# A change to a kernel

A Trainium2 kernel in raw Bass. Each change is traced through the code before it is run; then its result is given, and at the end why.

## The inputs

From the reference program:

~~~python
kernel_name = 'mk_recurrent_d1_jaxref_r8_0afde5'
~~~

The reference program's inputs, by name, type and shape:

~~~text
L0_attn_x: float32 [32, 256, 128]
L0_attn_ln1_w: float32 [128]
L0_attn_ln1_b: float32 [128]
L0_attn_ln2_w: float32 [128]
L0_attn_ln2_b: float32 [128]
L0_attn_time_decay: float32 [128]
L0_attn_time_first: float32 [128]
L0_attn_tmk: float32 [128]
L0_attn_tmv: float32 [128]
L0_attn_tmr: float32 [128]
L0_attn_att_kw: float32 [128, 128]
L0_attn_att_vw: float32 [128, 128]
L0_attn_att_rw: float32 [128, 128]
L0_attn_att_ow: float32 [128, 128]
L0_attn_f_tmk: float32 [128]
L0_attn_f_tmr: float32 [128]
L0_attn_f_kw: float32 [512, 128]
L0_attn_f_rw: float32 [128, 128]
L0_attn_f_vw: float32 [128, 512]
L0_ffn_gate_w: float32 [8, 128]
L0_ffn_shared_gate: float32 [256, 128]
L0_ffn_shared_up: float32 [256, 128]
L0_ffn_shared_down: float32 [128, 256]
L0_ffn_r_gate: float32 [8, 256, 128]
L0_ffn_r_up: float32 [8, 256, 128]
L0_ffn_r_down: float32 [8, 128, 256]
~~~

## The kernel

This version passes the check below. Parts that the changes do not touch are left out, as marked.

~~~python
import concourse.bass as bass
from concourse import mybir
from contextlib import ExitStack
BATCH, SEQ, CH = 32, 256, 128
TOKENS = BATCH * SEQ
P = 128
CHUNK = 512
BPC = CHUNK // SEQ
TPC = CHUNK // P
CHUNKS = TOKENS // CHUNK
TILES = TOKENS // P
FFN = 512
# ... lines 13 to 31 left out
def plan():
    steps = [[[] for _ in range(8)] for _ in range(CHUNKS + 2)]
    shared = [("S", m, q) for m in range(EARLY) for q in range(2)] + [("D", EARLY - 1, 0)]
    for k in range(8):
        steps[0][k].append(shared.pop(0))
    for i in range(1, E_STEP):
        for k in (0, 2, 4, 6):
            steps[i][k].append(shared.pop(0))
    steps[E_STEP][0] += shared
    slots = [("E", n) for n in range(-2, XTILES + 2)]
    steps[E_STEP][0] += slots[:2]
    slots = slots[2:]
    width = 9
    for n, slot in enumerate(slots):
        place = n * 8 * width // len(slots)
        steps[E_STEP + place // 8][place % 8].append(slot)
    late = [("S", m, q) for m in range(EARLY, LATE) for q in range(2)] + [("D", LATE - 1, 0)]
    for k, item in zip((0, 1, 2, 3, 4), late):
        steps[CHUNKS][k].append(item)
    for c in range(6):
# ... lines 52 to 58 stand in the diff
    f32, i32 = mybir.dt.float32, mybir.dt.int32
    ALU, ACT, AX = mybir.AluOpType, mybir.ActivationFunctionType, mybir.AxisListType
    xs_dram = nc.dram_tensor("tokens_by_expert", [XTILES * P, XROW], f32, kind="Internal").ap()
    routed_dram = nc.dram_tensor("routed_out", [TOKENS, CH], f32, kind="Internal").ap()
    ctx = ExitStack()
    with ctx:
        def sb(name, width, dt=f32):
            return ctx.enter_context(nc.sbuf_tensor(name, [P, width], dt))
        def sem(name):
            return ctx.enter_context(nc.semaphore(name))
        def bank(name):
            return ctx.enter_context(nc.psum_tensor(name, [P, CHUNK], f32))
        XN = sb("xn", TILES * XROW)
# ... lines 72 to 75 left out
        FKW = sb("fkw", FFN)
# ... lines 77 to 85 left out
        XI = [sb(f"xi{u}", CHUNK) for u in range(4)]
        BS = [sb(f"bs{u}", TPC * 6) for u in range(2)]
        MV = sb("mv", TILES * 2)
        NM, VE, RS, NB, V2 = (sb(n, TILES) for n in ("nm", "ve", "rs", "nb", "v2"))
        MX, POSF, SC = sb("mx", TILES), sb("posf", TILES), sb("sc", TILES)
        RT = sb("rt", 8 * EXPERTS)
        Z1, D1 = sb("z1", CHUNK), sb("d1", CHUNK)
        H1 = sb("h1", BPC * (SEQ + 1))
        XK, XV, XR = sb("xk", CHUNK), sb("xv", CHUNK), sb("xr", CHUNK)
        PP, E1, E2, EV = (sb(n, BPC * (SEQ + 1)) for n in ("pp", "e1", "e2", "ev"))
        BA = sb("bb_aa", 2 * BPC * (SEQ + 1))
        BB, AA = (BA[:, k * BPC * (SEQ + 1):(k + 1) * BPC * (SEQ + 1)] for k in range(2))
        DN, TV = sb("den_num", 2 * CHUNK), sb("tanh_d_and_value", 2 * CHUNK)
        (DEN, NUM), (TT, N2) = ((t[:, 0:CHUNK], t[:, CHUNK:2 * CHUNK]) for t in (DN, TV))
# ... lines 100 to 106 stand in the diff
        TF, UU = sb("tf", CHUNK), D2
        RK = sb("rk", 2 * CHUNK)
        KK = sb("kk", FQ * CHUNK)
        CAND, OH, CUM = (KK[:, k * TILES * EXPERTS:(k + 1) * TILES * EXPERTS] for k in range(3))
        TG = [sb(f"tg{q}", CHUNK) for q in range(EQ)]
        HS = [sb(f"hs{u}", EQ * CHUNK) for u in range(2)]
        XS = [sb(f"xs{u}", XROW) for u in range(NXS)]
        EW = [sb(f"ew{u}", EXW) for u in range(NEW)]
        XH = [sb(f"xh{u}", P + CH) for u in range(NXH)]
        PX = [sb(f"px{u}", EF) for u in range(2)]
        HX = [sb(f"hx{u}", EF) for u in range(NHX)]
        RR = [EW[u][:, 0:CHUNK] for u in range(4)]
# ... lines 119 to 124 stand in the diff
        s_w = sem("vectors_constants_router_loaded")
        s_wa = sem("attention_and_shared_weights_loaded")
        s_fill = sem("xs_dram_filled")
        s_pad = sem("pad_row_made")
        s_init = sem("constants_made")
        s_tok = sem("token_numbers_written")
        s_half = sem("output_weights_halved")
        s_settled = sem("settled")
        s_xi = [sem(f"x_loaded{u}") for u in range(4)]
        s_bn, s_mv, s_nm, s_ve = sem("x_partial_stats"), sem("x_stats"), sem("x_minus_mean"), sem("x_var_eps")
        s_rs, s_nb = sem("x_rstd"), sem("x_minus_mean_rstd")
        s_xn, s_xnt, s_xt = sem("xn_made"), sem("xn_transposed"), sem("xt_made")
        s_v2, s_r2 = sem("xn_variance"), sem("r2")
# ... lines 138 to 148 left out
        s_att, s_x2, s_bn2, s_mv2 = sem("att_out"), sem("x2"), sem("x2_partial_stats"), sem("x2_stats")
        s_sm2, s_rs2, s_z2, s_z2t = sem("x2_var_eps"), sem("x2_rstd"), sem("z2"), sem("z2_transposed")
        s_nm2, s_nb2 = sem("x2_minus_mean"), sem("x2_minus_mean_rstd")
        s_h2, s_d2, s_mix2 = sem("h2"), sem("d2"), sem("mixed2")
        s_fr, s_tf, s_fk, s_rk, s_kk = sem("fr"), sem("tanh_fr"), sem("fk"), sem("relu_fk"), sem("kk")
        s_kv, s_u, s_s = sem("kv"), sem("u"), sem("s")
# ... lines 155 to 168 left out
        def tiles(ap):
            return ap.rearrange("p (j c) -> p j c", j=TPC)
# ... lines 171 to 178 left out
        def part(t, c, w):
            return t[:, c * w:(c + 1) * w]
        rows_of_xn = XN[:, :].rearrange("p (n c) -> p n c", c=XROW)
        def xn(c):
            return rows_of_xn[:, c * TPC:(c + 1) * TPC, 0:CH]
# ... lines 184 to 188 left out
        def rows(dram, c):
            return dram[c * CHUNK:(c + 1) * CHUNK, :].rearrange("(j p) c -> p j c", p=P)
# ... lines 191 to 207 left out
        def _(sp):
            def load_x(c):
                if c >= 4:
                    sp.wait_ge(s_xn, c - 3)
                sp.dma_start(tiles(XI[c % 4][:, :]), rows(x, c)).then_inc(s_xi[c % 4], 16)
# ... lines 213 to 241 left out
            def load_final_x(c):
# ... lines 243 to 246 left out
                sp.dma_start(tiles(XI[c % 4][:, :]), rows(x, c)).then_inc(s_fx[c % 4], 16)
            def load_final_routed(c):
                if c >= 4:
                    sp.wait_ge(s_fy, c - 3)
                sp.dma_start(tiles(RR[c % 4]), rows(routed_dram, c)).then_inc(s_fr_in[c % 4], 16)
            def store(c):
                sp.wait_ge(s_fo, c + 1)
                sp.dma_start(rows(out, c), xn(c)).then_inc(s_out[c % 4], 16)
# ... lines 255 to 271 left out
        def _(pe):
            def first_transpose(c):
# ... lines 274 to 277 left out
                for j in range(TPC):
                    last = nc.tensor.transpose(part(b, j, P), xn_tile(c * TPC + j), ident)
                last.then_inc(s_xnt, 1)
            def logits(c):
# ... lines 282 to 285 left out
                for j in range(TPC):
                    t = c * TPC + j
                    last = nc.tensor.matmul(part(FBA[g % 2], t % GT, EXPERTS), part(XT, t, P), GW[:, :],
                                            start=True, stop=True)
                last.then_inc(s_lg, 1)
            def routing_prefix():
                pe.wait_ge(s_rt, RT_COUNTED)
                nc.tensor.matmul(FB[:, 0:EXPERTS], CST[:, K_TRI:K_TRI + P], RT[:, 0:EXPERTS], start=True, stop=True)
                nc.tensor.matmul(FB[:, EXPERTS:2 * EXPERTS], CST[:, K_ONE:K_ONE + P], RT[:, 0:EXPERTS],
                                 start=True, stop=True).then_inc(s_rm, 1)
            def z1_transpose(c):
# ... lines 297 to 299 left out
                for j in range(TPC):
                    last = nc.tensor.transpose(part(BK, j, P), part(Z1, j, P), ident)
                last.then_inc(s_z1t, 1)
            def key_value(c):
                pe.wait_ge(s_mix, 3 * c + 1)
                nc.tensor.matmul(BK[:, :], part(ATT, 0, CH), XK[:, :], start=True, stop=True).then_inc(s_k, 1)
                pe.wait_ge(s_mix, 3 * c + 2)
                if c > 0:
                    pe.wait_ge(s_n2, c)
                    pe.wait_ge(s_ev, c)
                else:
                    pe.wait_ge(s_xt, CHUNKS)
                nc.tensor.matmul(BV[:, :], part(ATT, 1, CH), XV[:, :], start=True, stop=True).then_inc(s_v, 1)
# ... lines 313 to 319 stand in the diff
                    pe.wait_ge(s_rt, RT_CHOSEN - 2)
                nc.tensor.matmul(FA[:, :], part(ATT, 2, CH), XR[:, :], start=True, stop=True).then_inc(s_r, 1)
# ... lines 322 to 328 stand in the diff
                    last = nc.tensor.matmul(part(FB, j, CH), part(RW, j, P), part(ATT, 3, CH), start=True, stop=True)
                last.then_inc(s_att, 1)
            def z2_transpose(c):
                pe.wait_ge(s_z2, TPC * c + TPC)
                for j in range(TPC):
                    last = nc.tensor.transpose(part(FB, j, P), part(Z2, j, P), ident)
                last.then_inc(s_z2t, 1)
            def ffn_receptance(c):
                pe.wait_ge(s_mix2, 2 * c + 1)
                for j in range(TPC):
                    last = nc.tensor.matmul(part(FB, j, CH), part(XR2, j, P), part(ATT, 4, CH), start=True, stop=True)
                last.then_inc(s_fr, 1)
            def ffn_key(c, q):
                if q == 0:
                    pe.wait_ge(s_mix2, 2 * c + 2)
# ... lines 344 to 352 stand in the diff
                    pe.wait_ge(s_u, c)
                for q in range(FQ):
                    pe.wait_ge(s_kk, 4 * c + 1 + q)
                    for j in range(TPC):
                        last = nc.tensor.matmul(part(BO, j, CH), KK[:, q * CHUNK + j * P:q * CHUNK + (j + 1) * P],
                                                part(FVW, q, CH), start=(q + j == 0), stop=(q + j == FQ + TPC - 2))
                last.then_inc(s_kv, 1)
            def shared_down(m):
                pe.wait_ge(s_hs, 2 * m + 2)
                b, h = ring(5 * (m + 1) + 2), HS[m % 2]
                for j in range(TPC):
                    for q in range(EQ):
                        last = nc.tensor.matmul(part(b, j, CH), h[:, q * CHUNK + j * P:q * CHUNK + (j + 1) * P],
                                                part(SDN, q, CH), start=(q == 0), stop=(q == EQ - 1))
                last.then_inc(s_sd, 1)
            def shared_part(m, q):
                if q == 0:
# ... lines 370 to 374 left out
                    elif m == 0:
# ... lines 376 to 378 left out
                nc.tensor.matmul(ring(5 * m + 3 * q)[:, :], part(SUP, q, P), part(XT, m, CHUNK), start=True, stop=True)\
# ... lines 380 to 382 left out
                elif m > 0:
                    pe.wait_ge(s_tg, 2 * m)
                nc.tensor.matmul(ring(5 * m + 3 * q + 1)[:, :], part(SUP, EQ + q, P), part(XT, m, CHUNK),
# ... lines 386 to 388 left out
            def expert_slot(n):
# ... lines 390 to 392 left out
                if 0 <= n < XTILES:
# ... lines 394 to 398 left out
                    for q in range(2 * EQ):
                        last = nc.tensor.matmul(part(GU[n % 2], q, P), part(w, q, P), xt[:, 0:P],
# ... lines 401 to 409 left out
                if n >= 2:
                    pe.wait_ge(s_hx, n - 1)
                    w, h = EW[(n - 2) % NEW], HX[(n - 2) % NHX]
                    for q in range(EQ):
                        last = nc.tensor.matmul(BX[:, P:P + CH], part(h, q, P), part(w, 2 * EQ + q, CH),
                                                start=(q == 0), stop=(q == EQ - 1))
                    last.then_inc(s_dn, 1)
            def fill(i, k):
                for kind, n, q in [(item + (0,))[:3] for item in PLAN[i][k]]:
                    if kind == "S":
                        shared_part(n, q)
                    elif kind == "D":
                        shared_down(n)
                    elif kind == "E":
                        expert_slot(n)
            def step(i):
                C, P1 = 0 < i <= CHUNKS, i + 1 < CHUNKS
# ... lines 427 to 436 stand in the diff
                if P1:
                    receptance(i + 1)
                fill(i, 2)
                if i == 0:
# ... lines 441 to 459 stand in the diff
                if c > 0:
                    logits(c - 1)
                if c == 9:
                    z1_transpose(0)
            logits(CHUNKS - 1)
            pe.wait_ge(s_wa, 16 * 5)
            pe.wait_ge(s_half, 1)
            key_value(0)
            receptance(0)
            for i in range(CHUNKS + 2):
                step(i)
        @block.scalar
        def _(act):
            for dst, src, s in ((VEC[:, 0:NVEC], vecs, s_w), (CST[:, :], cst, s_w), (GW[:, :], gate_w, s_w),
                                (ATT[:, :], att_w, s_wa), (SUP[:, :], sh_up, s_wa), (SDN[:, :], sh_dn, s_wa),
                                (FKW[:, :], f_kw, s_wa), (FVW[:, :], f_vw, s_wa)):
                act.dma_start(dst, src).then_inc(s, 16)
            def first_xn(c):
                act.wait_ge(s_nb, c + 1)
                for j in range(TPC):
                    t = c * TPC + j
                    last = nc.scalar.activation(xn_tile(t), part(XI[c % 4], j, P), ACT.Identity,
                                                bias=NB[:, t:t + 1], scale=RS[:, t:t + 1])
                last.then_inc(s_xn, 1)
            def first_xt(c):
                act.wait_ge(s_xnt, c + 1)
                nc.scalar.activation(part(XT, c, CHUNK), (BO, BV)[c % 2][:, :], ACT.Copy).then_inc(s_xt, 1)
# ... lines 487 to 499 left out
            def make_h1(c):
# ... lines 501 to 503 left out
                nc.scalar.activation(now(H1), batches(BK[:, :]), ACT.Identity, bias=vec(V_B1), scale=vec(V_G1))\
# ... lines 505 to 515 left out
            def receptance(c):
                act.wait_ge(s_r, c + 1)
                if c > 1:
                    act.wait_ge(s_tn, c - 1)
                nc.scalar.activation(TR[c % 2][:, :], FA[:, :], ACT.Tanh, scale=0.5).then_inc(s_tr, 1)
            def inverse_of_den(c):
                act.wait_ge(s_num, c + 1)
                if c > 0:
                    act.wait_ge(s_rw, c)
                nc.scalar.activation(LQ[:, :], DEN, ACT.Ln, bias=CST[:, K_ONE:K_ONE + 1]).then_inc(s_lq, 1)
                act.wait_ge(s_lq, c + 1)
                nc.scalar.activation(LQ[:, :], LQ[:, :], ACT.Exp, scale=-1.0).then_inc(s_iq, 1)
            def make_z2(c):
                act.wait_ge(s_nb2, c + 1)
# ... lines 530 to 536 stand in the diff
                act.wait_ge(s_z2t, c + 1)
                if c > 0:
                    act.wait_ge(s_mix2, 2 * c)
                nc.scalar.activation(now(H2), batches(FB[:, :]), ACT.Identity, bias=vec(V_B2), scale=vec(V_G2))\
                  .then_inc(s_h2, 1)
            def ffn_tanh(c):
                act.wait_ge(s_fr, c + 1)
                if c > 0:
                    act.wait_ge(s_u, c)
                nc.scalar.activation(TF[:, :], FB[:, :], ACT.Tanh, scale=0.5).then_inc(s_tf, 1)
            def ffn_relu(c, q):
# ... lines 548 to 554 stand in the diff
                    act.wait_ge(s_kv, c)
                elif q == 0:
                    act.wait_ge(s_rt, RT_DONE)
                nc.scalar.activation(part(KK, q, CHUNK), part(RK, q % 2, CHUNK), ACT.Square).then_inc(s_kk, 1)
            def shared_out(m):
                act.wait_ge(s_sd, m + 1)
                nc.scalar.activation(part(XT, m, CHUNK), ring(5 * (m + 1) + 2)[:, :], ACT.Copy).then_inc(s_sh, 1)
            def shared_part(m, q):
                act.wait_ge(s_sg, 2 * m + q + 1)
                if m > 0:
                    act.wait_ge(s_hs, 2 * m + q - 1)
                nc.scalar.activation(TG[q][:, :], ring(5 * m + 3 * q)[:, :], ACT.Silu).then_inc(s_tg, 1)
                if q == 0 and m not in (0, EARLY):
                    shared_out(m - 1)
            def scale_rows(n):
                act.wait_ge(s_xs[n % NXS], 16 * (n // NXS + 1))
                xs = XS[n % NXS]
                nc.scalar.activation(xs[:, 0:CH], xs[:, 0:CH], ACT.Identity, scale=xs[:, CH + 1:CH + 2])\
# ... lines 573 to 590 left out
            def final_part(c):
                if c < CHUNKS:
                    act.wait_ge(s_fy, c + 1)
                    nc.scalar.activation(part(XT, c, CHUNK), part(XT, c, CHUNK), ACT.Silu).then_inc(s_fw, 1)
            def fill(i, k):
                for kind, n, q in [(item + (0,))[:3] for item in PLAN[i][k]]:
                    if kind == "S":
                        shared_part(n, q)
                    elif kind == "D":
                        shared_out(n)
                    elif kind == "E":
                        expert_slot(n)
                    elif kind == "Z":
# ... lines 604 to 614 stand in the diff
                    scores()
                if i <= CHUNKS:
                    nc.scalar.preload_act_table_set("silu_and_others")
# ... lines 618 to 651 stand in the diff
            for c in range(CHUNKS):
                first_xn(c)
                if c > 0:
                    first_xt(c - 1)
                if c == 5:
                    second_rstd(0, GT, 0)
                    act.wait_ge(s_wa, 16 * 5)
                    nc.scalar.activation(part(ATT, 3, CH), part(ATT, 3, CH), ACT.Copy, scale=0.5).then_inc(s_half, 1)
                if c == 10:
                    act.wait_ge(s_init, 3)
                    make_h1(0)
            first_xt(CHUNKS - 1)
            second_rstd(GT, TILES, 1)
# ... lines 665 to 667 left out
        def _(pool):
# ... lines 669 to 681 left out
            def first(c):
# ... lines 683 to 686 left out
                nc.gpsimd.tensor_scalar(VE[:, a:b], var, EPS, None, ALU.add).then_inc(s_ve, 1)
                nc.gpsimd.tensor_scalar(NM[:, a:b], mean, -1.0, None, ALU.mult).then_inc(s_nm, 1)
# ... lines 689 to 692 left out
                nc.gpsimd.tensor_tensor(NB[:, a:b], NM[:, a:b], RS[:, a:b], ALU.mult).then_inc(s_nb, 1)
            def second_variance(a, b, n):
                mean, var = stats(MV, a, b)
                nc.gpsimd.tensor_tensor(V2[:, a:b], RS[:, a:b], var, ALU.mult).then_inc(s_v2, 1)
                pool.wait_ge(s_v2, 3 * n + 1)
                nc.gpsimd.tensor_tensor(V2[:, a:b], V2[:, a:b], RS[:, a:b], ALU.mult).then_inc(s_v2, 1)
                pool.wait_ge(s_v2, 3 * n + 2)
                nc.gpsimd.tensor_scalar(V2[:, a:b], V2[:, a:b], EPS, None, ALU.add).then_inc(s_v2, 1)
# ... lines 701 to 705 left out
            def rstd_of_x2(c):
                mean, var = stats(MV2, 0, TPC)
                pool.wait_ge(s_mv2, TPC * (c + 1))
                if c > 0:
                    pool.wait_ge(s_z2, TPC * c)
                settle(pool)
                nc.gpsimd.tensor_scalar(SM2[:, 0:TPC], var, EPS, None, ALU.add).then_inc(s_sm2, 1)
                nc.gpsimd.tensor_scalar(SM2[:, 2 * TPC:3 * TPC], mean, -1.0, None, ALU.mult).then_inc(s_nm2, 1)
                pool.wait_ge(s_sm2, c + 1)
                nc.gpsimd.tensor_tensor(SM2[:, TPC:2 * TPC], SM2[:, 0:TPC], NH[:, 0:TPC], ALU.pow).then_inc(s_rs2, 1)
                pool.wait_ge(s_nm2, c + 1)
                pool.wait_ge(s_rs2, c + 1)
                nc.gpsimd.tensor_tensor(SM2[:, 2 * TPC:3 * TPC], SM2[:, 2 * TPC:3 * TPC], SM2[:, TPC:2 * TPC],
                                        ALU.mult).then_inc(s_nb2, 1)
# ... lines 720 to 729 left out
                        routed_dram, bass.IndirectOffsetOnAxis(ap=XS[(n - 2) % NXS][:, CH:CH + 1].bitcast(i32), axis=0),
                        XH[n % NXH][:, P:P + CH], None,
                        bounds_check=TOKENS - 1, oob_is_err=False).then_inc(s_yo[n % NXH], 16)
            def fill(i, k):
                for kind, n, q in [(item + (0,))[:3] for item in PLAN[i][k]]:
                    if kind == "E":
                        expert_slot(n)
            sending = iter(range(TILES))
            def scatter(count):
                for _, t in zip(range(count), sending):
                    scatter_rows(t)
            def step(i):
# ... lines 742 to 750 stand in the diff
                    fill(i, k)
                if i == 0:
                    pool.wait_ge(s_fill, 16)
                    pool.wait_ge(s_rt, RT_PLACED)
                    pool.wait_ge(s_sc, 3)
                    pool.wait_ge(s_tok, 1)
                    scatter(4)
            token_numbers()
            for c in range(CHUNKS):
                first(c)
                if c == 3:
                    second_variance(0, GT, 0)
# ... lines 763 to 767 left out
        def _(dve):
            def first_stats(c):
# ... lines 770 to 772 left out
                for j in range(TPC):
                    nc.vector.bn_stats(part(BS[c % 2], j, 6), part(XI[c % 4], j, P)).then_inc(s_bn, 1)
            def first_aggregate(c):
                dve.wait_ge(s_bn, TPC * c + TPC)
                settle(dve)
                for j in range(TPC):
                    nc.vector.bn_aggr(part(MV, c * TPC + j, 2), part(BS[c % 2], j, 6)).then_inc(s_mv, 1)
# ... lines 780 to 787 left out
            rt = [part(RT, k, E) for k in range(8)]
            tot, before_me, counts, tiles_of, upto, base = rt[0], rt[1], rt[2], rt[3], rt[4], rt[5]
            cmp = CAND[:, :].rearrange("p (e k) -> p e k", e=E)
            def routing_choice(g):
                a, b = g * GT, (g + 1) * GT
                lg = part(FBA[g % 2], 0, GT * E).rearrange("p (j e) -> p j e", e=E)
                cand = part(CAND, g, GT * E).rearrange("p (j e) -> p j e", e=E)
# ... lines 795 to 798 left out
                link(nc.vector.tensor_tensor(cand, cand, CST[:, K_E8:K_E8 + E].unsqueeze(1).to_broadcast([P, GT, E]),
                                             ALU.mult))
# ... lines 801 to 803 left out
            def routing_counts():
                dve.wait_ge(s_oh, CHUNKS // GROUP)
                for e in range(E):
                    link(nc.vector.tensor_tensor_scan(cum[:, e, :], CST[:, K_ONE:K_ONE + J], oh[:, e, :], 0.0,
                                                      ALU.mult, ALU.add))
                link(nc.vector.tensor_copy(tot, cum[:, :, J - 1]))
            def routing_starts():
                dve.wait_ge(s_rm, 1)
                link(nc.vector.tensor_copy(before_me, FB[:, 0:E]))
                link(nc.vector.tensor_copy(counts, FB[:, E:2 * E]))
                link(nc.vector.tensor_tensor(cmp, counts.unsqueeze(2).to_broadcast([P, E, J]),
                                             CST[:, K_CAP:K_CAP + J].unsqueeze(1).to_broadcast([P, E, J]), ALU.is_gt))
                link(nc.vector.tensor_reduce(tiles_of, cmp, AX.X, ALU.add))
                link(nc.vector.tensor_tensor_scan(upto, CST[:, K_ONE:K_ONE + E], tiles_of, 0.0, ALU.mult, ALU.add))
                link(nc.vector.tensor_tensor(base, upto, tiles_of, ALU.subtract))
                link(nc.vector.tensor_scalar(base, base, float(P), -1.0, ALU.mult, ALU.add))
                link(nc.vector.tensor_tensor(base, base, before_me, ALU.add))
            def routing_rows():
                link(nc.vector.tensor_tensor(cum, cum, base.unsqueeze(2).to_broadcast([P, E, J]), ALU.add))
                link(nc.vector.tensor_tensor(cum, cum, oh, ALU.mult))
                link(nc.vector.tensor_reduce(POSF[:, :], CUM[:, :].rearrange("p (e j) -> p j e", e=E), AX.X, ALU.add))
                link(nc.vector.tensor_copy(POS[:, :], POSF[:, :]))
                X = 72
                last = CAND[0:1, 0:X * (E - 1)].rearrange("p (n e) -> p n e", e=E - 1)
                link(nc.vector.tensor_tensor(last, CST[0:1, K_TILE:K_TILE + X].unsqueeze(2).to_broadcast([1, X, E - 1]),
                                             upto[0:1, 0:E - 1].unsqueeze(1).to_broadcast([1, X, E - 1]), ALU.is_ge))
                nc.vector.tensor_reduce(CUM[0:1, 0:X], last, AX.X, ALU.add).then_inc(s_oh, 1)
                dve.wait_ge(s_oh, CHUNKS // GROUP + 1)
                link(nc.vector.tensor_copy(ET[0:1, 0:X], CUM[0:1, 0:X]))
            def make_z1(c):
                dve.wait_ge(s_r2, 2 if c < GROUP else 4)
                dve.wait_ge(s_xn, c + 1)
                if c > 0:
                    dve.wait_ge(s_z1t, c)
                nc.vector.tensor_tensor(tiles(Z1[:, :]), xn(c), per_tile(part(R2, c, TPC)), ALU.mult)\
                  .then_inc(s_z1, 1)
            def time_mixes(c):
# ... lines 841 to 843 left out
                for dst, m in ((XK, V_TMK), (XV, V_TMV), (XR, V_TMR)):
                    nc.vector.scalar_tensor_tensor(batches(dst[:, :]), batches(D1[:, :]), vec(m), before(H1),
                                                   ALU.mult, ALU.add).then_inc(s_mix, 1)
            def running_max(c):
                dve.wait_ge(s_k, c + 1)
                for b in range(BPC):
                    o = b * (SEQ + 1) + 1
                    nc.vector.tensor_tensor_scan(PP[:, o:o + SEQ], vec(V_W).to_broadcast([P, SEQ]),
                                                 part(BK, b, SEQ), NEG, ALU.add, ALU.max).then_inc(s_pp, 1)
            def difference_of_key(c):
                dve.wait_ge(s_pp, 2 * c + 2)
                if c > 0:
                    dve.wait_ge(s_aa, c)
                nc.vector.tensor_tensor(now(E2), batches(BK[:, :]), now(PP), ALU.subtract).then_inc(s_b, 1)
            def differences(c):
                if c > 0:
                    dve.wait_ge(s_aa, c)
                nc.vector.scalar_tensor_tensor(now(E1), before(PP), vec(V_W), now(PP), ALU.add, ALU.subtract)\
                  .then_inc(s_a, 1)
                if c > 0:
# ... lines 864 to 873 stand in the diff
                dve.wait_ge(s_tt, c + 1)
                dve.wait_ge(s_v, c + 1)
                if c > 0:
                    dve.wait_ge(s_num, c)
                nc.vector.scalar_tensor_tensor(N2, TT, 1.0, BV[:, :], ALU.subtract, ALU.mult).then_inc(s_n2, 1)
            def wkv_a(c):
                dve.wait_ge(s_ev, c + 1)
                nc.vector.tensor_tensor_scan(AA, E1[:, :], EV[:, :], 0.0, ALU.mult, ALU.add).then_inc(s_aa, 1)
            def weighted_sums(c):
                dve.wait_ge(s_bb, c + 1)
                dve.wait_ge(s_aa, c + 1)
                if c > 0:
# ... lines 886 to 889 left out
                nc.vector.scalar_tensor_tensor(dn, tt, 1.0, ba, ALU.add, ALU.mult).then_inc(s_w1b, 1)
            def den_and_num(c):
                dve.wait_ge(s_w1b, c + 1)
                dve.wait_ge(s_n2, c + 1)
                nc.vector.tensor_tensor(DN[:, :], DN[:, :], TV[:, :], ALU.subtract).then_inc(s_num, 1)
            def make_tn(c):
                dve.wait_ge(s_num, c + 1)
                dve.wait_ge(s_tr, c + 1)
                nc.vector.scalar_tensor_tensor(NUM, TR[c % 2][:, :], 1.0, NUM, ALU.add, ALU.mult)\
                  .then_inc(s_tn, 1)
            def make_rw(c):
                dve.wait_ge(s_tn, c + 1)
                dve.wait_ge(s_iq, c + 1)
                if c > 0:
                    dve.wait_ge(s_att, c)
# ... lines 905 to 917 stand in the diff
                    nc.vector.bn_aggr(part(MV2, j, 2), part(BS2, j, 6)).then_inc(s_mv2, 1)
            def channel_mixes(c):
                dve.wait_ge(s_h2, c + 1)
# ... lines 921 to 926 stand in the diff
                    nc.vector.scalar_tensor_tensor(batches(dst[:, :]), batches(D2[:, :]), vec(m), before(H2),
                                                   ALU.mult, ALU.add).then_inc(s_mix2, 1)
            def make_s(c):
                dve.wait_ge(s_kv, c + 1)
                dve.wait_ge(s_tf, c + 1)
# ... lines 932 to 938 stand in the diff
                dve.wait_ge(s_su, 2 * m + q + 1)
                if q == 0 and m > 1:
                    dve.wait_ge(s_sd, m - 1)
                nc.vector.tensor_tensor(part(HS[m % 2], q, CHUNK), TG[q][:, :], ring(5 * m + 3 * q + 1)[:, :], ALU.mult)\
                  .then_inc(s_hs, 1)
            def expert_slot(n):
                if 0 <= n < XTILES:
                    dve.wait_ge(s_px, n + 1)
                    if n >= NHX:
                        dve.wait_ge(s_dn, n - NHX + 1)
                    nc.vector.tensor_tensor(HX[n % NHX][:, :], PX[n % 2][:, :], GU[n % 2][:, EF:2 * EF], ALU.mult)\
                      .then_inc(s_hx, 1)
            def final_part(c):
                if c > 0:
                    dve.wait_ge(s_fw, c)
                    dve.wait_ge(s_s, c)
                    nc.vector.tensor_tensor(xn(c - 1), tiles(part(XT, c - 1, CHUNK)), xn(c - 1), ALU.mult)\
                      .then_inc(s_fv, 1)
                if c < CHUNKS:
                    dve.wait_ge(s_fr_in[c % 4], 16 * (c // 4 + 1))
                    dve.wait_ge(s_sh, c + 1)
                    nc.vector.tensor_tensor(part(XT, c, CHUNK), RR[c % 4], part(XT, c, CHUNK), ALU.add).then_inc(s_fy, 1)
                if c > 0:
                    u = (c - 1) % 4
                    dve.wait_ge(s_fv, c)
                    dve.wait_ge(s_fx[u], 16 * ((c - 1) // 4 + 1))
                    nc.vector.tensor_tensor(xn(c - 1), xn(c - 1), tiles(XI[u][:, :]), ALU.add).then_inc(s_fo, 1)
            def fill(i, k):
                for kind, n, q in [(item + (0,))[:3] for item in PLAN[i][k]]:
                    if kind == "S":
                        shared_part(n, q)
                    elif kind == "E":
                        expert_slot(n)
                    elif kind == "Z":
                        final_part(n)
            def step(i):
# ... lines 975 to 1020 stand in the diff
                if c > 0:
                    first_aggregate(c - 1)
                if c == 1:
                    dve.wait_ge(s_w, 16 * 3)
                    dve.wait_ge(s_w0, 1)
                    nc.vector.tensor_scalar(vec(V_W), vec(V_W), -1.0, None, ALU.mult).then_inc(s_w1, 1)
                    dve.wait_ge(s_w1, 1)
                    dve.wait_ge(s_init, 3)
                if c in (7, 11):
                    routing_choice((c - 7) // GROUP)
                if c == 9:
                    make_z1(0)
# ... lines 1033 to 1037 left out
            difference_of_key(0)
            differences(0)
            make_z1(1)
# ... lines 1041 to 1054 left out
def kernel(**inputs):
# ... lines 1056 to 1061 left out
    att = np.concatenate([a["attn_" + k].T for k in ("att_kw", "att_vw", "att_rw", "att_ow", "f_rw")], 1)
    arrays = {
# ... lines 1064 to 1067 left out
        "f_kw": a["attn_f_kw"].T,
        "f_vw": a["attn_f_vw"].T.reshape(FQ, P, CH).transpose(1, 0, 2).reshape(P, FQ * CH),
        "gate_w": a["ffn_gate_w"].T,
        "sh_up": np.concatenate([a["ffn_shared_gate"].T, a["ffn_shared_up"].T], 1),
        "sh_dn": a["ffn_shared_down"].T.reshape(EQ, P, CH).transpose(1, 0, 2).reshape(P, EQ * CH),
# ... lines 1073 to 1085 left out
~~~

## The check

Each version is built for the chip and then run in the instruction-level simulator with its race detector on. The run must end, and the outputs must be finite and agree with the reference within bounds. A version can fail by a data race, a semaphore race, a deadlock, NaN or inf, wrong values, a read of memory that it has not written, or a refusal by the build. The simulator fills memory that was never written with NaN and refuses most reads of bytes that still belong to an earlier tile.

## Change 1, to the kernel above

~~~diff
--- before.py
+++ after.py
@@ -52,7 +52,7 @@
         steps[CHUNKS - 1][c + 2].append(("Z", c))
     for c in range(6, CHUNKS):
         steps[CHUNKS][min(c - 6, 7)].append(("Z", c))
-    steps[CHUNKS + 1][0].append(("Z", CHUNKS))
+    steps[CHUNKS + 1][7].append(("Z", CHUNKS))
     return steps
 PLAN = plan()
 def program(nc, x, vecs, cst, att_w, f_kw, f_vw, gate_w, sh_up, sh_dn, ex_w, out):
@@ -100,7 +100,8 @@
         DD, LQ = sb("dd", CHUNK), sb("lq", CHUNK)
         TR = [sb(f"tr{u}", CHUNK) for u in range(2)]
         RW = sb("rw", CHUNK)
-        X2, Z2 = sb("x2", CHUNK), sb("z2", CHUNK)
+        X2 = [sb(f"x2{u}", CHUNK) for u in range(2)]
+        Z2 = sb("z2", CHUNK)
         BS2, MV2, SM2 = sb("x2_bs", TPC * 6), sb("x2_mv", TPC * 2), sb("x2_sm", 3 * TPC)
         H2 = sb("h2", BPC * (SEQ + 1))
         D2, XK2, XR2 = sb("d2", CHUNK), sb("xk2", CHUNK), sb("xr2", CHUNK)
@@ -119,6 +120,7 @@
         BK, BV = bank("bank_k"), bank("bank_v")
         FA, FB = bank("bank_fa"), bank("bank_fb")
         FBA = (FB, FA)
+        KB = (FA, FB, FB, FA)
         BO = bank("bank_out")
         RING = [bank(f"bank_ring{u}") for u in range(3)]
         GU, BX = RING[0:2], RING[2]
@@ -313,7 +315,7 @@
             def receptance(c):
                 pe.wait_ge(s_mix, 3 * c + 3)
                 if c > 2:
-                    pe.wait_ge(s_rk, 4 * c - 9)
+                    pe.wait_ge(s_rk, 4 * c - 8)
                 elif c > 0:
                     pe.wait_ge(s_tr, c)
                 else:
@@ -322,7 +324,7 @@
             def attention_out(c):
                 pe.wait_ge(s_rw, c + 1)
                 if c > 0:
-                    pe.wait_ge(s_rk, 4 * c)
+                    pe.wait_ge(s_rk, 4 * c - 1)
                 else:
                     pe.wait_ge(s_rt, RT_DONE)
                 for j in range(TPC):
@@ -344,9 +346,11 @@
                     pe.wait_ge(s_tr, min(c + 3, CHUNKS))
                 elif q == 1:
                     pe.wait_ge(s_tf, c + 1)
+                elif q == 2:
+                    pe.wait_ge(s_rk, 4 * c + 2)
                 else:
-                    pe.wait_ge(s_rk, 4 * c + q - 1)
-                nc.tensor.matmul((FA, FB)[q % 2][:, :], part(FKW, q, P), XK2[:, :], start=True, stop=True)\
+                    pe.wait_ge(s_rk, 4 * c + 1)
+                nc.tensor.matmul(KB[q][:, :], part(FKW, q, P), XK2[:, :], start=True, stop=True)\
                   .then_inc(s_fk, 1)
             def ffn_value(c):
                 if c > 0:
@@ -427,10 +431,15 @@
                 if P1:
                     z1_transpose(i + 1)
                 if i > 1:
+                    ffn_key(i - 2, 2)
+                    ffn_key(i - 2, 3)
+                if C:
+                    attention_out(i - 1)
+                if i > 1:
                     ffn_value(i - 2)
                 fill(i, 0)
                 if C:
-                    attention_out(i - 1)
+                    z2_transpose(i - 1)
                 if P1:
                     key_value(i + 1)
                 fill(i, 1)
@@ -441,19 +450,14 @@
                     routing_prefix()
                 fill(i, 3)
                 if C:
-                    z2_transpose(i - 1)
+                    ffn_receptance(i - 1)
+                    ffn_key(i - 1, 0)
                 fill(i, 4)
                 fill(i, 5)
                 if C:
-                    ffn_receptance(i - 1)
-                    ffn_key(i - 1, 0)
+                    ffn_key(i - 1, 1)
                 fill(i, 6)
-                if C:
-                    ffn_key(i - 1, 1)
-                    ffn_key(i - 1, 2)
                 fill(i, 7)
-                if C:
-                    ffn_key(i - 1, 3)
             pe.wait_ge(s_w, 16 * 3)
             for c in range(CHUNKS):
                 first_transpose(c)
@@ -530,7 +534,7 @@
                 if c > 0:
                     act.wait_ge(s_z2t, c)
                 for j in range(TPC):
-                    nc.scalar.activation(part(Z2, j, P), part(X2, j, P), ACT.Identity,
+                    nc.scalar.activation(part(Z2, j, P), part(X2[c % 2], j, P), ACT.Identity,
                                          bias=SM2[:, 2 * TPC + j:2 * TPC + j + 1],
                                          scale=SM2[:, TPC + j:TPC + j + 1]).then_inc(s_z2, 1)
             def make_h2(c):
@@ -548,7 +552,7 @@
                 act.wait_ge(s_fk, 4 * c + q + 1)
                 if c > 0 or q >= 2:
                     act.wait_ge(s_kk, 4 * c + q - 1)
-                nc.scalar.activation(part(RK, q % 2, CHUNK), (FA, FB)[q % 2][:, :], ACT.Relu).then_inc(s_rk, 1)
+                nc.scalar.activation(part(RK, q % 2, CHUNK), KB[q][:, :], ACT.Relu).then_inc(s_rk, 1)
             def ffn_square(c, q):
                 act.wait_ge(s_rk, 4 * c + q + 1)
                 if q == 0 and c > 0:
@@ -604,11 +608,17 @@
                         final_part(n)
             def step(i):
                 C, T, P1 = 0 < i <= CHUNKS, i < CHUNKS, i + 1 < CHUNKS
+                if C:
+                    nc.scalar.preload_act_table_set("natural_log_exp_and_others")
+                    inverse_of_den(i - 1)
+                if i > 1:
+                    ffn_relu(i - 2, 2)
+                    ffn_square(i - 2, 2)
                 if P1:
                     make_h1(i + 1)
-                if C:
-                    nc.scalar.preload_act_table_set("natural_log_exp_and_others")
-                    inverse_of_den(i - 1)
+                if i > 1:
+                    ffn_relu(i - 2, 3)
+                    ffn_square(i - 2, 3)
                 if T:
                     decays(i)
                 if i == 0:
@@ -618,34 +628,29 @@
                 if i == 0:
                     tanh_d(0)
                     receptance(0)
+                if C:
+                    make_z2(i - 1)
                 fill(i, 0)
+                if C:
+                    make_h2(i - 1)
                 fill(i, 1)
                 if P1:
                     receptance(i + 1)
                 fill(i, 2)
-                if C:
-                    make_z2(i - 1)
                 fill(i, 3)
-                if C:
-                    make_h2(i - 1)
-                fill(i, 4)
-                fill(i, 5)
                 if C:
                     ffn_tanh(i - 1)
                     ffn_relu(i - 1, 0)
                     ffn_square(i - 1, 0)
-                fill(i, 6)
+                fill(i, 4)
+                fill(i, 5)
                 if C:
                     ffn_relu(i - 1, 1)
                     ffn_square(i - 1, 1)
-                    ffn_relu(i - 1, 2)
-                    ffn_square(i - 1, 2)
+                fill(i, 6)
                 fill(i, 7)
                 if P1:
                     tanh_d(i + 1)
-                if C:
-                    ffn_relu(i - 1, 3)
-                    ffn_square(i - 1, 3)
             nc.scalar.preload_act_table_set("natural_log_exp_and_others")
             act.wait_ge(s_w, 16 * 3)
             nc.scalar.activation(vec(V_W), vec(V_DECAY), ACT.Exp).then_inc(s_w0, 1)
@@ -742,9 +747,9 @@
                 C, T, P1 = 0 < i <= CHUNKS, i < CHUNKS, i + 1 < CHUNKS
                 if P1:
                     make_d1(i + 1)
+                if C:
+                    rstd_of_x2(i - 1)
                 fill(i, 0)
-                if C:
-                    rstd_of_x2(i - 1)
                 if 0 < i < E_STEP:
                     scatter(12)
                 for k in range(1, 8):
@@ -864,10 +869,11 @@
                     dve.wait_ge(s_tt, c)
                 nc.vector.scalar_tensor_tensor(batches(DD[:, :]), before(PP), vec(V_FIRST), batches(BK[:, :]),
                                                ALU.subtract, ALU.subtract).then_inc(s_d, 1)
-            def wkv_b(c):
+            def exp_value(c):
                 dve.wait_ge(s_e2, c + 1)
                 dve.wait_ge(s_v, c + 1)
                 nc.vector.tensor_tensor(now(EV), now(E2), batches(BV[:, :]), ALU.mult).then_inc(s_ev, 1)
+            def wkv_b(c):
                 dve.wait_ge(s_e1, c + 1)
                 nc.vector.tensor_tensor_scan(BB, E1[:, :], E2[:, :], 0.0, ALU.mult, ALU.add).then_inc(s_bb, 1)
             def value_of_now(c):
@@ -905,13 +911,13 @@
                 nc.vector.tensor_tensor(RW[:, :], NUM, LQ[:, :], ALU.mult).then_inc(s_rw, 1)
             def make_x2(c):
                 dve.wait_ge(s_att, c + 1)
-                if c > 0:
-                    dve.wait_ge(s_s, c)
-                    dve.wait_ge(s_z2, TPC * c)
-                nc.vector.tensor_tensor(tiles(X2[:, :]), tiles(FB[:, :]), xn(c), ALU.add).then_inc(s_x2, 1)
+                if c > 1:
+                    dve.wait_ge(s_s, c - 1)
+                    dve.wait_ge(s_z2, TPC * (c - 1))
+                nc.vector.tensor_tensor(tiles(X2[c % 2][:, :]), tiles(FB[:, :]), xn(c), ALU.add).then_inc(s_x2, 1)
                 dve.wait_ge(s_x2, c + 1)
                 for j in range(TPC):
-                    nc.vector.bn_stats(part(BS2, j, 6), part(X2, j, P)).then_inc(s_bn2, 1)
+                    nc.vector.bn_stats(part(BS2, j, 6), part(X2[c % 2], j, P)).then_inc(s_bn2, 1)
                 dve.wait_ge(s_bn2, TPC * c + TPC)
                 settle(dve)
                 for j in range(TPC):
@@ -921,6 +927,7 @@
                 if c > 0:
                     dve.wait_ge(s_mix2, 2 * c)
                     dve.wait_ge(s_fk, 4 * c)
+                    dve.wait_ge(s_s, c)
                 nc.vector.tensor_tensor(batches(D2[:, :]), now(H2), before(H2), ALU.subtract).then_inc(s_d2, 1)
                 dve.wait_ge(s_d2, c + 1)
                 for dst, m in ((XR2, V_FTMR), (XK2, V_FTMK)):
@@ -932,7 +939,7 @@
                 nc.vector.scalar_tensor_tensor(UU[:, :], TF[:, :], 1.0, BO[:, :], ALU.add, ALU.mult).then_inc(s_u, 1)
                 dve.wait_ge(s_u, c + 1)
                 dve.wait_ge(s_sct[c], 16 * TPC)
-                nc.vector.scalar_tensor_tensor(xn(c), tiles(UU[:, :]), 0.5, tiles(X2[:, :]), ALU.mult, ALU.add)\
+                nc.vector.scalar_tensor_tensor(xn(c), tiles(UU[:, :]), 0.5, tiles(X2[c % 2][:, :]), ALU.mult, ALU.add)\
                   .then_inc(s_s, 1)
             def shared_part(m, q):
                 dve.wait_ge(s_tg, 2 * m + q + 1)
@@ -975,46 +982,49 @@
                 C, T, P1 = 0 < i <= CHUNKS, i < CHUNKS, i + 1 < CHUNKS
                 if T and i > 0:
                     value_of_now(i)
+                if i + 2 < CHUNKS and i > 0:
+                    make_z1(i + 2)
+                if C:
+                    make_rw(i - 1)
+                    make_x2(i - 1)
                 if P1:
                     time_mixes(i + 1)
-                if C:
-                    make_rw(i - 1)
+                if T:
+                    exp_value(i)
+                fill(i, 0)
+                if i == 0:
+                    routing_counts()
+                    value_of_now(0)
                 if T:
                     wkv_b(i)
                 if i > 1:
                     make_s(i - 2)
-                fill(i, 0)
-                if C:
-                    make_x2(i - 1)
-                if i == 0:
-                    routing_counts()
-                    value_of_now(0)
                 if T:
                     wkv_a(i)
                 fill(i, 1)
                 if i == 0:
                     routing_starts()
+                if C:
+                    channel_mixes(i - 1)
+                fill(i, 2)
                 if T:
                     weighted_sums(i)
-                fill(i, 2)
+                fill(i, 3)
+                if i == 0:
+                    routing_rows()
                 if T:
                     den_and_num(i)
                     make_tn(i)
-                fill(i, 3)
-                if i == 0:
-                    routing_rows()
-                if C:
-                    channel_mixes(i - 1)
                 fill(i, 4)
                 if P1:
                     running_max(i + 1)
-                    difference_of_key(i + 1)
                 fill(i, 5)
                 if P1:
+                    difference_of_key(i + 1)
                     differences(i + 1)
+                if i == 0:
+                    make_z1(2)
                 fill(i, 6)
-                if i + 2 < CHUNKS:
-                    make_z1(i + 2)
                 fill(i, 7)
             for c in range(CHUNKS):
                 first_stats(c)
~~~

### Trace

1. The diff, in order.
 - `("Z", CHUNKS)` moves from fill 0 to fill 7 of the last step.
 - `X2` becomes two buffers of CHUNK fp32 (2 KiB more per partition).
 - `KB = (FA, FB, FB, FA)` names the bank of each key quarter.
 - PE: `receptance` waits `s_rk` 4c-8, `attention_out` waits 4c-1, `ffn_key` q=2 waits 4c+2 and q=3 waits 4c+1; quarters 2 and 3 move to the next step, and attention_out and z2_transpose move earlier.
 - ACT: `make_z2`, `ffn_relu` and the step order change. Pool: `rstd_of_x2` goes before fill 0.
 - DVE: `wkv_b` is split into `exp_value` and `wkv_b`; `make_x2`, `channel_mixes`, `make_s` and the step order change.

2. Order of `s_rk`. ACT issues quarters 0 and 1 of chunk c in step c+1, then 2 and 3 at the head of step c+2. The count order stays 4c+1, 4c+2, 4c+3, 4c+4. PE issues keys 0 and 1 in step c+1 and keys 2 and 3 at the head of step c+2, so `s_fk` keeps its order too.

3. Bank FA on PE, steady step i. The order is key(i-2,3) into FA, then receptance(i+1) into FA, then key(i-1,0) into FA.
 - Key(i-2,3) must follow the relu of key 0 of chunk i-2: `pe.wait_ge(s_rk, 4 * c + 1)` gives that.
 - Receptance(c=i+1) must follow relu(i-2,3), which is count 4(i-2)+4 = 4i-4. The wait `4 * c - 8` is 4i-4, so it agrees. At c=3 (i=2) it is 4: chunk 0 complete.
 - For c=1 and 2, `s_tr >= c` covers the previous receptance. At c=2 (step 1) no key has yet used FA.
 - Key(c,0) waits `s_tr` min(c+3, CHUNKS). At step i, c=i-1, this is i+2, the tanh of receptance(i+1), issued earlier in the same step on both queues. At the end it is CHUNKS=16. In step CHUNKS-1 min(17,16)=16 is receptance(15), issued in step 14. In step 16, c=15, FA's last user is key(14,3) of the same step, and no receptance stands between.

4. That last case: step 16 issues key(14,2), key(14,3), attention_out(15), z2_transpose(15), ffn_receptance(15), key(15,0) into FA. Is relu(14,3), count 60, forced before key(15,0)? `s_tr >= 16` does not give it. Key(15,0) waits `s_mix2 >= 32`, from `channel_mixes(15)`, which waits `s_fk >= 60` and `s_s >= 15`. `s_s` = 15 comes from make_s(14), which waits `s_kv >= 15`; ffn_value(14) waits `s_kk` up to 4*14+4 = 60, and the square 60 waits `s_rk >= 60`. So relu(14,3) is complete. The same chain serves step 15, c=14: receptance(16) is absent, and channel_mixes(14) waits `s_s >= 14`, hence relu(13,3). It holds.

5. Bank FB. Order in step i: key(i-2,2), attention_out(i-1), z2_transpose(i-1), ffn_receptance(i-1), key(i-1,1), next key(i-1,2).
 - Key(c,2) into FB waits `s_rk >= 4c+2`, the relu of key(c,1).
 - attention_out(c=i-1) must follow relu(i-2,2), count 4(i-2)+3 = 4c-1. The wait is 4c-1.
 - z2_transpose needs make_x2 to have read FB: `s_z2 >= 4c+4` follows `s_nb2`, `s_mv2` and `s_x2`.
 - ffn_receptance waits `s_mix2 >= 2c+1`, after `s_h2`, the reader of FB. Key 1 waits `s_tf`.

6. Other PE uses of FB: routing_prefix in step 0 only, where C and i>1 are false. attention_out(0) in step 1 waits `s_rt` RT_DONE.

7. Bank BO: ffn_value(c) waits `s_u >= c`, which is the previous make_s. BO also takes first transposes, which end before.

8. X2. make_x2(c) writes X2[c%2], last used by chunk c-2: `s_s >= c-1` covers make_s(c-2), and `s_z2 >= 4(c-1)` covers make_z2(c-2). BS2 and MV2 are still single. BS2(c) is rewritten by bn_stats after bn_aggr(c-1), and bn_aggr writes MV2, which rstd_of_x2(c-1) reads on Pool. Is the Pool read ordered before bn_aggr(c)? Formerly `s_z2 >= TPC*c` gave it, being after `s_nb2 >= c`. Now make_x2(c) waits only `s_z2 >= 4(c-1)`, that is make_z2(c-2). Another route: make_x2(c) waits `s_att >= c+1`; attention_out(c) on PE follows, in PE program order, z2_transpose(c-1), which waited `s_z2 >= 4c`. The increment of `s_att` happens on a matmul behind that wait, so it carries make_z2(c-1), hence `s_nb2 >= c`, rstd_of_x2(c-1). Closed for MV2.
 BS2: bn_aggr(c-1) incremented `s_mv2`, on which rstd waited. Through the same chain DVE's bn_stats(c) follows it.

9. SM2: rstd_of_x2(c) waits `s_z2 >= TPC*c`, unchanged. Z2 in make_z2(c): `s_z2t >= c`, present.

10. D2 and UU share bytes (`TF, UU = sb(...), D2`). make_s(c-1) writes UU in step c+1, before channel_mixes(c) in that step; make_s reads UU into xn and increments `s_s`. channel_mixes(c) waits the added `s_s >= c`. In reverse, make_s(i-2) writes UU after channel_mixes(i-2) of the previous step has read D2: `s_kv >= c+1` follows the key matmuls, which waited `s_mix2 >= 2c+2`. XK2 is rewritten after `s_fk >= 4c`, all four previous keys.

11. TF: ffn_tanh(c) waits `s_u >= c`. H2: make_h2(c) waits `s_mix2 >= 2c`.
 KK: square q=0 waits `s_kv >= c`. RK: relu(c,q) waits `s_kk >= 4c+q-1`, the square two earlier, same half.

12. LQ and inverse_of_den: waits `s_num >= c+1` and `s_rw >= c`; ACT now issues it before make_h1. No wait is lost.

13. DVE moves. exp_value(i) writes EV; it waits `s_e2` and `s_v`. The earlier reader of EV, wkv_a(i-1), completes before its `s_aa`; difference_of_key(i) waits `s_aa >= i` on DVE. E2 is overwritten by `difference_of_key(i+1)` before waits on BB? wkv_b(i) reads E2 and E1. That call waits `s_aa >= i+1`, and weighted_sums(i) before it waited `s_bb >= i+1` on the same queue.
 BA: wkv_b(i) writes BB after weighted_sums(i-1) read it. make_rw(i-1) earlier in the step waits `s_tn >= i`, behind `s_num`, behind `s_w1b`; some lines of weighted_sums are left out.
 NUM: make_rw(i-1) reads it before weighted_sums(i); `make_x2` waits `s_att >= i`, behind `s_rw`.

14. make_z1(i+2) moves to the head. It waits `s_z1t >= i+2`, z1_transpose(i+1), issued by PE at the head of step i. In PE order z1_transpose(i+1) precedes keys 2 and 3. Its left-out waits include freeing BK, last read by the DD line in differences(i) of step i-1; make_h1(i) is older. What if they include something DVE makes after make_z1? z1_transpose(i+1) needs Z1(i+1), made in step i-1 at its head; BK's readers running_max(i), differences(i) run in step i-1. At i=0 make_z1(2) sits after differences(1), and z1_transpose(1) needs make_z1(1) from the prologue.

15. Deadlock walk, step i=2. PE: z1_transpose(3), key(0,2) on `s_rk >= 2`, key(0,3), attention_out(1) on `s_rw >= 2` and `s_rk >= 3`. ACT: inverse_of_den(1) on `s_num >= 2`, relu(0,2), square, make_h1(3), relu(0,3) (`s_kk >= 2`), decays(2), make_z2(1). DVE: value_of_now(2), which needs `s_tt` (tanh_d(2), end of ACT step 1) and `s_v`; make_z1(4); make_rw(1); make_x2(1), which waits `s_att >= 2`; `s_s >= 1` applies only from c=2. At step i=3, make_x2(2) waits `s_s >= 1`, make_s(0) from step 2. PE ffn_value(0) needs `s_kk` 4, before make_z2 on ACT.
 make_s(0) in step 2 needs `s_kv`, PE before fill 0; DVE fill 0 before it waits on slot work of PE and ACT. key_value(3) needs time_mixes(3), from make_h1(3), which DVE issues before exp_value; its wait `s_ev >= 2` and `s_n2` are older.
 z2_transpose(1) stands before key_value(3) on PE and needs make_z2(1), ACT after decays(2). decays(2) needs differences already made in step 1. Fill 0 of ACT lies after make_z2 while PE's lies before z2_transpose, so slot consumers on ACT follow without needing z2.
 PE fill 0 may wait for ACT/DVE results of earlier slots; in step 2 those were issued in earlier fills. DVE fill 0 follows make_x2 and time_mixes(i+1), and time_mixes needs make_h1, which needs z1_transpose. No cycle.

16. Final pieces: step 17 has C false. PE: key(15,2), key(15,3), ffn_value(15). ACT: relu and square 2 and 3. DVE: make_s(15), then Z 16 in fill 7. final_part(16) waits `s_s >= 16`; in fill 7 it follows make_s(15), whereas fill 0 would precede it. Z items for c<16 wait `s_s >= c`: Z 15 in step 16 fill 7 needs `s_s` 15, made in step 16. Z 6 in step 16 fill 0 precedes make_s(14) and needs 6. Step 15's Z 0 to 5 need at most 5.

17. final_part(15) uses XT chunk 14 and xn(14) after make_s(14). load_final_x order on SP is unchanged; its left-out guards concern XI. Space grows by 2 KiB; the total cannot be formed.

18. Weighing. No operand is new in kind. The riskiest new access is key(15,0) into FA with no receptance between, closed by `dve.wait_ge(s_s, c)` in channel_mixes; next is bn_aggr into MV2, closed by PE's order of z2_transpose(c-1) before attention_out(c). The space total and left-out waits remain open. The forecast is a pass.

Verdict before the run: it passes the check (chance of passing: 77 in 100).

### Result

The version passed the check.

## Why change 1 passed

A near version failed with a data race:

~~~text
RaceCondition: Single-core race (core 0)
WRITE(d2) without proper synchronization with prior op READ(d2) which is DVE instruction #260, but this WRITE is only synchronized with DVE instructions through #259.
Prior Instruction I-7078 : DVE TensorScalarPtr wait:S[rows_of_chunk0_scattered]>=64 out=[dt.float32@xn_set:[[8448, 128], [132, 4], [1, 128]]] in=[dt.float32@d2_set:[[512, 128], [1, 512]], 0.5, dt.float32@x20_set:[[512, 128], [1, 512]]] op0=AluOpType.mult reverse0=False op1=AluOpType.add reverse1=False apply_transpose=False is_tensor_scalar_addr=False is_scalar_tensor_tensor=True is_tensor_tensor_scan=False negate_second_output=False  update:S[s]++1
[cut]
~~~

From that version to this one:

~~~diff
--- before.py
+++ after.py
@@ -53,5 +53,5 @@
     for c in range(6, CHUNKS):
         steps[CHUNKS][min(c - 6, 7)].append(("Z", c))
-    steps[CHUNKS + 1][0].append(("Z", CHUNKS))
+    steps[CHUNKS + 1][7].append(("Z", CHUNKS))
     return steps
 PLAN = plan()
@@ -928,4 +928,5 @@
                     dve.wait_ge(s_mix2, 2 * c)
                     dve.wait_ge(s_fk, 4 * c)
+                    dve.wait_ge(s_s, c)
                 nc.vector.tensor_tensor(batches(D2[:, :]), now(H2), before(H2), ALU.subtract).then_inc(s_d2, 1)
                 dve.wait_ge(s_d2, c + 1)
~~~

It could most easily have broken at the alias `TF, UU = sb("tf", CHUNK), D2`. In step i the DVE issues `make_s(i - 2)`, whose last instruction reads `UU`, and later `channel_mixes(i - 1)`, whose first write goes to `D2`, the same bytes.

The earlier kernel separated them in `make_x2(c)`, issued between the two, by `dve.wait_ge(s_s, c)`. The change relaxes that wait to `c - 1` and issues `make_x2` before `make_s`, so the protection goes. The new `dve.wait_ge(s_s, c)` in `channel_mixes` restores it: for c = 1 it waits for `make_s(0)`.

The near version lacks that line. It also keeps `("Z", CHUNKS)` in fill 0 of the last step, where `final_part(16)` would wait for `s_s >= 16` ahead of `make_s(15)` on the DVE; that comes long after chunk 0 and cannot cause the reported race. Its message names I-7078, which reads `d2` and `x20`, waits on `rows_of_chunk0_scattered` and increments `s`: this is `make_s(0)`. The writer is cut; in the printed DVE order the next write to these bytes is the subtract into `D2` in `channel_mixes(1)`, with #259 likely the write of `UU` already awaited through `s_u`.

The deciding rule comes from the message: a DVE write must be synchronized with an earlier DVE read of the same bytes. The Trainium skill's page on the Vector engine measures stale same-engine read-after-write; it does not measure this write-after-read order, so harm on a chip is not run.

The trace in hindsight. Step 10 decided it: it found the alias and the added wait. Step 18 credits the same line only for bank FA, which does not depend on it: `make_s(14)` waits for `s_kv >= 15` on the DVE before `channel_mixes(15)`, and on ACT `ffn_square(14, 3)` waits for `s_rk >= 60` before `make_z2(15)`.

Step 15 is false in "its wait `s_ev >= 2` and `s_n2` are older": `key_value(3)` waits for 3 on both, from `exp_value(2)` and `value_of_now(2)`, issued in that same step 2. No cycle follows, as both precede DVE fill 0 and wait only for `key_value(2)`'s `s_v`, for `s_num >= 2` from step 1 and for ACT results; the DVE work ahead of `exp_value(2)` needs `attention_out(1)` and `make_h1(3)`, neither of which waits for `key_value(3)`.

Step 6, "Other PE uses of FB: routing_prefix", omits `logits`, which writes `FBA[g % 2]` before the step loop.

Steps 13, 14 and 15 lean on left-out lines (DN's sums, the waits of `z1_transpose`, `decays`). The pass settles those and the space total of step 17 for the build and simulator.

To carry over. When a change reorders one engine's stages or relaxes a wait for a newly doubled buffer, check which still-single aliased buffers, here `UU` and `D2`, relied on that same wait, and find the line that now orders their last read before the next write.
